# A change to a kernel

A Trainium2 kernel in raw Bass. Each change is traced through the code before it is run; then its result is given, and at the end why.

## The inputs

From the reference program:

~~~python
kernel_name = 'mk_prb_d1_jaxref_r4_9f1a00'
~~~

The reference program's inputs, by name, type and shape:

~~~text
L0_attn_x: float32 [4, 1024, 256]
L0_attn_miu_x: float32 [1, 1, 256]
L0_attn_lambda_: float32 [5, 1, 1, 256]
L0_attn_A_lora: float32 [256, 160]
L0_attn_B_lora: float32 [5, 32, 256]
L0_attn_td_miu: float32 [1, 1, 256]
L0_attn_td_A: float32 [256, 64]
L0_attn_td_B: float32 [64, 256]
L0_attn_u: float32 [4, 64]
L0_attn_Wr: float32 [256, 256]
L0_attn_Wk: float32 [256, 256]
L0_attn_Wv: float32 [256, 256]
L0_attn_Wg: float32 [256, 256]
L0_attn_Wo: float32 [256, 256]
L0_attn_gn_gamma: float32 [256]
L0_attn_gn_beta: float32 [256]
L0_ffn_w_gate: float32 [704, 256]
L0_ffn_w_up: float32 [704, 256]
L0_ffn_w_down: float32 [256, 704]
~~~

## The kernel

This version passes the check below. Parts that the changes do not touch are left out, as marked.

~~~python
from contextlib import ExitStack
import concourse.bass as bass
from concourse import mybir
F32 = mybir.dt.float32
F32R = mybir.dt.float32r
I32 = mybir.dt.int32
U32 = mybir.dt.uint32
ALU = mybir.AluOpType
ACT = mybir.ActivationFunctionType
AX = mybir.AxisListType
P = 128
B, T, C = 4, 1024, 256
L = 128
CHUNKS = T // L
HALVES = C // P
HS = 64
H = C // HS
UNITS = B * H
N = B * L
R_LORA, TD_R, MIXES = 32, 64, 5
I = 704
BLOCK = 16
HI = I // 2
NB = HI // BLOCK
MASKED = 5
KT = -(-I // P)
REST = I - (KT - 1) * P
PIECE = I
GU_PIECES = 2 * C * I // P // PIECE
PIECES = 3 * C * I // P // PIECE
GU_TILES = 2 * I // P
LEVELS = [1 << n for n in range(7)]
W_MIX, K_MIX, V_MIX, R_MIX, G_MIX = range(MIXES)
LN_EPS = 1e-5
GN_EPS = 1e-5 * H
MAGIC = 1.5 * 2.0 ** 22
BELOW = 1.0 - 2.0 ** -24
EXPONENT = 0x7F800000
MIU_X, LAMBDA, TD_MIU, U_BONUS, GAMMA, BETA = 0, 2, 12, 14, 16, 18
VECS = 20
HBS = HALVES * B
DT_AT = {m: 2 * HBS * L - 2 * HBS * L // m for m in LEVELS + [L]}
MASK_AT = {m: L - L // m for m in LEVELS}
class Count:
    def __init__(self):
        self.n, self.base, self.per_step, self.step = 0, 0, 0, 0
    def next_step(self, step):
        if isinstance(step, int) and step == 1:
            self.base = self.n
        else:
            self.per_step = self.per_step or self.n
        self.n, self.step = 0, step - 1
    def one(self):
        self.n += 1
        return 1
    def total(self):
        return self.step * self.per_step + (self.base + self.n)
def through(step, n=1):
    return step * n + n
def before(step, n=1):
    return step * n
def later(step):
    return not isinstance(step, int) or step > 0
def bcast(ap, n):
    shape = list(ap.shape) + [n]
    return ap.unsqueeze(len(ap.shape)).broadcast_to(shape)
def build(nc, x, vecs, w_lora, b_lora, td_a, td_b, w_proj, w_gu, w_dn, ident, masks, head_ones, out):
    with ExitStack() as ctx:
        def sb(name, shape, dt=F32):
            return ctx.enter_context(nc.sbuf_tensor(name, shape, dt))
        consts = sb("consts", [P, 2 * HALVES + P])
# ... lines 72 to 113 left out
        rk = ee[:].rearrange("p h (b t) -> p (h b) t", b=B)
        bon = sb("bon", [P, B, H])
# ... lines 116 to 128 left out
        def in_raw(width):
            nonlocal end
            end += width
            return raw[:, end - width:end]
# ... lines 133 to 137 left out
        pair = [ctx.enter_context(nc.psum_tensor(f"pair{n}", [P, 1024], F32)) for n in range(2)]
        ft = ctx.enter_context(nc.psum_tensor("ft", [P, 1024], F32))
        gu = ctx.enter_context(nc.psum_tensor("gu", [P, 1024], F32))
        dn = ft[:, 768:1024]
        def sem(name):
            return ctx.enter_context(nc.semaphore(name))
# ... lines 144 to 146 left out
        s_kmm, s_vmm, s_rmm, s_gmm, s_bonmm = sem("s_kmm"), sem("s_vmm"), sem("s_rmm"), sem("s_gmm"), sem("s_bonmm")
        s_lev, s_tk, s_ymm, s_kv, s_tyn, s_omm = sem("s_lev"), sem("s_tk"), sem("s_ymm"), sem("s_kv"), sem("s_tyn"), sem("s_omm")
        s_gu, s_trh, s_dn, s_wt = sem("s_gu"), sem("s_trh"), sem("s_dn"), sem("s_wt")
        s_res, s_xnt, s_lh, s_xqt, s_tdh, s_dec = sem("s_res"), sem("s_xnt"), sem("s_lh"), sem("s_xqt"), sem("s_tdh"), sem("s_dec")
        s_k, s_v, s_r, s_g, s_ktok, s_z0 = sem("s_k"), sem("s_v"), sem("s_r"), sem("s_g"), sem("s_ktok"), sem("s_z0")
        s_sg, s_hxt, s_wev, s_keep = sem("s_sg"), sem("s_hxt"), sem("s_wev"), sem("s_keep")
        s_init, s_lnvar, s_xn, s_xm, s_mix, s_tree = sem("s_init"), sem("s_lnvar"), sem("s_xn"), sem("s_xm"), sem("s_mix"), sem("s_tree")
        s_bon, s_rup, s_msk, s_y, s_gnvar, s_state = sem("s_bon"), sem("s_rup"), sem("s_msk"), sem("s_y"), sem("s_gnvar"), sem("s_state")
        s_xql, s_wlo, s_lhi, s_llo, s_bhi, s_blo = sem("s_xql"), sem("s_wlo"), sem("s_lhi"), sem("s_llo"), sem("s_bhi"), sem("s_blo")
        s_z, s_xqn, s_att, s_hm, s_hqn, s_fo, s_wq = sem("s_z"), sem("s_xqn"), sem("s_att"), sem("s_hm"), sem("s_hqn"), sem("s_fo"), sem("s_wq")
        s_clear, s_pinit, s_dx, s_xx, s_rk, s_kup, s_vb = sem("s_clear"), sem("s_pinit"), sem("s_dx"), sem("s_xx"), sem("s_rk"), sem("s_kup"), sem("s_vb")
        s_lnr, s_yn, s_xq, s_hx, s_wsc = sem("s_lnr"), sem("s_yn"), sem("s_xq"), sem("s_hx"), sem("s_wsc")
        dve_own, act_own, pool_own = sem("dve_own"), sem("act_own"), sem("pool_own")
        dve_did, act_did, pool_did = Count(), Count(), Count()
        x_v = x.rearrange("b (c t) k -> c t b k", t=L)
        out_v = out.rearrange("b (c t) k -> c t b k", t=L)
        CONST_LOADS = 11
# ... lines 164 to 167 left out
        GU_GROUPS = len(weight_groups)
# ... lines 169 to 173 left out
        def _(sp):
            def load(step):
                if later(step):
                    sp.wait_ge(s_res, before(step))
                    sp.wait_ge(s_xn, before(step))
                sp.dma_start(xl[:], x_v[step]).then_inc(s_xl, 16)
            def store(step):
                sp.wait_ge(s_att, through(step))
                sp.wait_ge(s_fo, through(step, 4))
                sp.dma_start(out_v[step], ot).then_inc(s_store, 16)
# ... lines 184 to 196 left out
            sp.dma_start(masks_sb[:], masks).then_inc(s_raw, 16)
            sp.dma_start(consts[:, 0:2 * HALVES], head_ones).then_inc(s_raw, 16)
            load(1)
            load(2)
# ... lines 201 to 208 left out
        def _(pe):
            def head_transposes(step):
                pe.wait_ge(s_xn, through(step))
                for h in range(HALVES):
                    for b in range(B):
                        at = h * N + b * L
                        t = pe.transpose(pair[1][:, at:at + L], xn[:, b, h * P:(h + 1) * P], ident_sb)
                t.then_inc(s_txn, 1)
            def head_transposes_q(step):
                pe.wait_ge(s_xq, through(step))
                if later(step):
                    pe.wait_ge(s_hm, before(step, 8))
                else:
                    pe.wait_ge(s_wlo, GU_GROUPS)
                for h in range(HALVES):
                    for b in range(B):
                        at = h * N + b * L
                        t = pe.transpose(gu[:, at:at + L], xv[:, b * C + h * P:b * C + (h + 1) * P], ident_sb)
                t.then_inc(s_txq, 1)
            def mix(f, to):
                for h in range(HALVES):
                    for n, (ws, ls) in enumerate(((wblora_hi, lh_hi), (wblora_lo, lh_hi), (wblora_hi, lh_lo))):
                        mm = pe.matmul(to[:, h * N:(h + 1) * N], ws[:, f, h * P:(h + 1) * P], ls[:, f // 4, :], start=(n == 0), stop=(n == 2))
                mm.then_inc(s_miu, 1)
            def project(to, w, f):
                for h in range(HALVES):
                    for k in range(HALVES):
                        mm = pe.matmul(to[:, h * N:(h + 1) * N], wproj[:, w, k, h * P:(h + 1) * P], xx[:, f, k, :],
                                       start=(k == 0), stop=(k == HALVES - 1))
                return mm
            def gate_up(step, u):
                b, hh = u // 2, u % 2
                if u == 0:
                    pe.wait_ge(s_xql, through(step))
                else:
                    pe.wait_ge(s_hm, before(step, 8) + u)
                terms = [(k, xs, ws) for k in range(HALVES) for xs, ws in ((xqt_hi, wgu_hi), (xqt_hi, wgu_lo), (xqt_lo, wgu_hi))]
                for part in range(2):
                    c0 = part * I + hh * HI
                    for n, (k, xs, ws) in enumerate(terms):
                        mm = pe.matmul(gu[:, part * 512:part * 512 + HI], xs[:, k, b * L:(b + 1) * L], ws[:, k, c0:c0 + HI],
                                       start=(n == 0), stop=(n == len(terms) - 1))
                mm.then_inc(s_gu, 1)
            def hidden_transposes(step, b):
                pe.wait_ge(s_hx, before(step, 8) + 2 * b + 2)
                if b:
                    pe.wait_ge(s_fo, before(step, 4) + b)
                elif later(step):
                    pe.wait_ge(s_fo, before(step, 4))
                for t in range(KT):
                    w = P if t < KT - 1 else REST
                    tr = pe.transpose(ft[0:w, t * P:(t + 1) * P], hx[:, b % 2, t * P:t * P + w], ident_sb)
                tr.then_inc(s_trh, 1)
            def down(step, b):
                pe.wait_ge(s_hxt, before(step, 4) + b + 1)
                for t in range(KT):
                    w = P if t < KT - 1 else REST
                    mm = pe.matmul(dn, hxt[0:w, t, :], wdn[0:w, t, :], start=(t == 0), stop=(t == KT - 1))
                mm.then_inc(s_dn, 1)
            def level(step, n):
                m = LEVELS[n]
                if n == 0:
                    pe.wait_ge(s_g, through(step))
                    pe.wait_ge(s_rk, through(step))
                else:
                    pe.wait_ge(s_rup, before(step, 7) + n)
                    pe.wait_ge(s_kup, before(step, 7) + n)
                if n == 1:
                    pe.wait_ge(s_bon, through(step))
                if n >= 2 and n - 2 < MASKED:
                    pe.wait_ge(s_msk, before(step, MASKED) + n - 1)
                to = pair[n % 2]
                for hb in range(HBS):
                    for q in range(2):
                        rows = slice(q * HS, q * HS + HS)
                        odd = rr[rows, hb].rearrange("p (n two m) -> p n two m", two=2, m=m)[:, :, 1, :]
                        c0 = (q * HBS + hb) * HS
                        mm = pe.matmul(to[:, c0:c0 + HS].rearrange("p (n m) -> p n m", m=m), kk[rows, hb, :], odd, start=True, stop=True)
                mm.then_inc(s_lev, 1)
            def weight_transposes(g):
                pieces, tiles = weight_groups[g]
                pe.wait_ge(s_wsc, pieces)
                if 2 <= g < GU_GROUPS:
                    pe.wait_ge(s_wev, g - 1)
                    pe.wait_ge(s_wlo, g - 1)
                if g > GU_GROUPS:
                    pe.wait_ge(s_wev, g)
                to = ft if g % 2 or g >= GU_GROUPS else gu
                for slot, (c0, w) in enumerate(tiles):
                    t = pe.transpose(to[0:w, slot * P:(slot + 1) * P], raw[:, c0:c0 + w], ident_sb)
                t.then_inc(s_wt, 1)
            def y_transposes(step):
                pe.wait_ge(s_yn, through(step))
                for hb in range(HBS):
                    h, b = hb // B, hb % B
                    t = pe.transpose(pair[0][:, hb * P:(hb + 1) * P], yy[:, b, h * P:(h + 1) * P], ident_sb)
                t.then_inc(s_tyn, 1)
            def output_projection(step):
                pe.wait_ge(s_z, through(step))
                for b in range(B):
                    for k in range(HALVES):
                        mm = pe.matmul(pair[1][:, b * C:(b + 1) * C], zz[:, k, b * L:(b + 1) * L], wproj[:, 4, k, :],
                                       start=(k == 0), stop=(k == HALVES - 1))
                mm.then_inc(s_omm, 1)
            def recurrence(step, more=True):
                pe.wait_ge(s_keep, through(step, 2))
                pe.wait_ge(s_rup, through(step, 7))
                pe.wait_ge(s_kup, through(step, 7))
                if later(step):
                    pe.wait_ge(s_state, before(step))
                for hb in range(HBS):
                    if hb == HBS // 2 and more:
                        head_transposes(step + 1)
                    h, b = hb // B, hb % B
                    to, n = pair[0][:, hb * P:(hb + 1) * P], b * HALVES + h
                    pe.matmul(to, att[:, hb, :], vz[:, n, 0:2, :].rearrange("p q j -> p (q j)"), start=True, stop=False)
                    pe.matmul(to, att[:, HBS + hb, :], vz[:, n, 1:3, :].rearrange("p q j -> p (q j)"), start=False, stop=False)
                    mm = pe.matmul(to, rr[:, hb, :], state[:, hb, :], start=False, stop=True)
                mm.then_inc(s_ymm, 1)
            def front(step, tail=True):
                prev = step - 1
# ... lines 330 to 341 left out
                for t in range(2):
                    for k in range(HALVES):
                        mm = pe.matmul(pair[0][:, t * N:(t + 1) * N], walora[:, k, t * P:(t + 1) * P], xmt[:, k, :],
                                       start=(k == 0), stop=(k == HALVES - 1))
                mm.then_inc(s_lora, 1)
                if tail:
                    pe.wait_ge(s_ktok, through(prev))
                    for hb in range(HBS):
                        h, b = hb // B, hb % B
                        mm = pe.matmul(pair[1][:, hb * P:(hb + 1) * P].rearrange("p (q j) -> p q j", q=2), ktok[:, hb, :], vv[:, b * HALVES + h], start=True, stop=True)
                    mm.then_inc(s_kv, 1)
                    down(prev, 1)
                pe.wait_ge(s_llo, through(step))
# ... lines 355 to 364 left out
                for k in range(HALVES):
                    mm = pe.matmul(pair[0][:, 0:N], wtda[:, k, :], xx[:, W_MIX, k, :], start=(k == 0), stop=(k == HALVES - 1))
                mm.then_inc(s_tda, 1)
                pe.wait_ge(s_mix, before(step, 5) + 2)
                mix(V_MIX, pair[1])
# ... lines 370 to 375 left out
                for h in range(HALVES):
                    mm = pe.matmul(pair[1][:, h * N:(h + 1) * N], wtdb[:, h * P:(h + 1) * P], tdh[:], start=True, stop=True)
                mm.then_inc(s_wmm, 1)
                if not tail:
                    weight_transposes(0)
                    weight_transposes(1)
                if tail:
# ... lines 383 to 385 left out
                    gate_up(prev, 6)
                pe.wait_ge(s_dec, through(step))
                mix(R_MIX, pair[1])
                if tail:
                    pe.wait_ge(s_z0, through(prev))
                else:
                    pe.wait_ge(s_k, through(step))
                pe.wait_ge(s_xx, before(step, 5) + 3)
                for b in range(B):
                    for k in range(HALVES):
                        mm = pe.matmul(pair[0][:, b * C:(b + 1) * C], xx[:, V_MIX, k, b * L:(b + 1) * L], wproj[:, 1, k, :],
                                       start=(k == 0), stop=(k == HALVES - 1))
                mm.then_inc(s_vmm, 1)
                if tail:
                    pe.wait_ge(s_mix, before(step, 5) + 4)
                    output_projection(prev)
                    gate_up(prev, 7)
                pe.wait_ge(s_v, through(step))
                mix(G_MIX, pair[0])
                if not tail:
                    weight_transposes(2)
                if tail:
                    pe.wait_ge(s_att, through(prev))
                else:
                    pe.wait_ge(s_mix, before(step, 5) + 4)
                pe.wait_ge(s_xx, before(step, 5) + 4)
                project(pair[1], 2, R_MIX).then_inc(s_rmm, 1)
                head_transposes_q(step)
                pe.wait_ge(s_mix, before(step, 5) + 5)
                pe.wait_ge(s_xx, before(step, 5) + 5)
                project(pair[0], 3, G_MIX).then_inc(s_gmm, 1)
                if tail:
                    hidden_transposes(prev, 3)
            def finish(step):
                recurrence(step, more=False)
                down(step, 0)
                gate_up(step, 4)
                hidden_transposes(step, 1)
                down(step, 1)
                gate_up(step, 5)
                gate_up(step, 6)
                gate_up(step, 7)
                hidden_transposes(step, 2)
                y_transposes(step)
                down(step, 2)
                hidden_transposes(step, 3)
                output_projection(step)
                down(step, 3)
            def levels(step, more=True, tail=True):
                level(step, 0)
                for hb in range(HBS):
                    c0 = 2 * (hb // B)
                    mm = pe.matmul(pair[1][:, hb * P:(hb + 1) * P], rk[:, hb, :], consts[:, c0:c0 + P], start=True, stop=True)
                mm.then_inc(s_bonmm, 1)
                level(step, 1)
                gate_up(step, 0)
                level(step, 2)
                gate_up(step, 1)
                level(step, 3)
                gate_up(step, 2)
                level(step, 4)
                gate_up(step, 3)
                level(step, 5)
                if tail:
                    down(step - 1, 3)
                level(step, 6)
                if not tail:
                    weight_transposes(GU_GROUPS)
                    weight_transposes(GU_GROUPS + 1)
                    pe.wait_ge(s_wev, len(weight_groups))
                hidden_transposes(step, 0)
            pe.wait_ge(s_const, 16 * CONST_LOADS)
            head_transposes(0)
            pe.wait_ge(s_blo, 1)
            front(0, tail=False)
            levels(0, tail=False)
            front(1)
            levels(1)
            with pe.Fori(2, CHUNKS - 1) as step:
                front(step)
# ... lines 466 to 470 left out
        def _(act):
            def head_xnt(step):
                act.wait_ge(s_txn, through(step))
                if later(step):
                    act.wait_ge(s_xx, before(step, 5))
                    act.wait_ge(s_xm, before(step))
                    act.copy(xnt[:, :, 0:1], xnt[:, :, L:L + 1]).then_inc(act_own, act_did.one())
                    act.wait_ge(act_own, act_did.total())
                act.copy(xnt0, pair[1][:].rearrange("p (n t) -> p n t", t=L)).then_inc(s_xnt, 1)
            def head_xqt(step):
                act.wait_ge(s_txq, through(step))
                if later(step):
                    act.wait_ge(s_gu, before(step, 8))
                act.copy(xqt_hi[:], gu[:].rearrange("p (h n) -> p h n", h=HALVES)).then_inc(s_xqt, 1)
            def head_xn(step):
                act.wait_ge(s_lnr, through(step))
                if later(step):
                    act.wait_ge(s_txn, before(step))
                    act.wait_ge(s_xqn, before(step))
                for b in range(B):
                    ins = act.activation(xn[:, b, :], xl[:, b, :], ACT.Identity, bias=lns[:, 2, b:b + 1], scale=lns[:, 3, b:b + 1])
                    if b < B - 1:
                        ins.then_inc(act_own, act_did.one())
                ins.then_inc(s_xn, 1)
            def keep_block(step, n):
                m = LEVELS[n]
                act.wait_ge(s_msk, through(step, MASKED))
                act.wait_ge(s_lev, before(step, 7) + n + 1)
                for pair_of in range(L // (2 * m)):
                    keys, queries = slice(2 * m * pair_of, 2 * m * pair_of + m), slice(2 * m * pair_of + m, 2 * m * (pair_of + 1))
                    src = pair[n % 2][keys].rearrange("p (u n m) -> p u n m", u=UNITS, m=m)[:, :, pair_of, :]
                    ins = act.copy(att[keys, :, queries], src)
                    if pair_of < L // (2 * m) - 1:
                        ins.then_inc(act_own, act_did.one())
                ins.then_inc(s_keep, 1)
            def weight_copy(g):
                _, tiles = weight_groups[g]
                act.wait_ge(s_wt, g + 1)
                src, n = (ft if g % 2 or g >= GU_GROUPS else gu), len(tiles) // 2
                if g < GU_GROUPS:
                    act.copy(wgu_hi[:, :, 4 * g * P:(4 * g + n) * P].rearrange("p h (j c) -> p j h c", c=P),
                             src[:, 0:2 * n * P].rearrange("p (j h c) -> p j h c", h=HALVES, c=P)).then_inc(s_wev, 1)
                elif tiles[-1][1] == P:
                    act.copy(wdn[:, 0:n, :], src[:, 0:n * C].rearrange("p (t c) -> p t c", c=C)).then_inc(s_wev, 1)
                else:
                    act.copy(wdn[:, KT - n:KT - 1, :], src[:, 0:(n - 1) * C].rearrange("p (t c) -> p t c", c=C)).then_inc(act_own, act_did.one())
                    act.copy(wdn[0:REST, KT - 1, :], src[0:REST, (n - 1) * C:n * C]).then_inc(s_wev, 1)
            def silu(step, u):
                act.wait_ge(s_gu, before(step, 8) + u + 1)
                if u >= 2:
                    act.wait_ge(s_hm, before(step, 8) + u - 1)
                elif later(step):
                    act.wait_ge(s_hm, before(step, 8))
                act.activation(sg[:, u % 2, :], gu[:, 0:HI], ACT.Silu).then_inc(s_sg, 1)
            def hidden(step, b):
                act.wait_ge(s_trh, before(step, 4) + b + 1)
                if b:
                    act.wait_ge(s_dn, before(step, 4) + b)
                elif later(step):
                    act.wait_ge(s_dn, before(step, 4))
                act.copy(hxt[:, 0:KT - 1, :], ft[:, 0:(KT - 1) * P].rearrange("p (t n) -> p t n", n=P)).then_inc(act_own, act_did.one())
                act.copy(hxt[0:REST, KT - 1, :], ft[0:REST, (KT - 1) * P:KT * P]).then_inc(s_hxt, 1)
            def both(ap):
                return ap.rearrange("p (h n) -> p h n", h=HALVES)
            def affine(step):
                act.wait_ge(s_tyn, through(step))
                if later(step):
                    act.wait_ge(s_omm, before(step))
                for h in range(HALVES):
                    ins = act.activation(zz[:, h, :], pair[0][:, h * N:(h + 1) * N], ACT.Identity,
                                         bias=vec[:, BETA + h:BETA + h + 1], scale=vec[:, GAMMA + h:GAMMA + h + 1])
                    if h == 0:
                        ins.then_inc(act_own, act_did.one())
                ins.then_inc(s_z0, 1)
            def front(step, tail=True):
                prev = step - 1
                if tail:
# ... lines 548 to 572 left out
                if later(step):
                    act.wait_ge(s_state, before(step))
                    act.wait_ge(s_kup, before(step, 7))
                    act.wait_ge(s_rup, before(step, 7))
                    act.wait_ge(s_dec, before(step))
                for h in range(HALVES):
                    act.activation(ee[:, h, :], pair[1][:, h * N:(h + 1) * N], ACT.Exp,
                                   bias=vec[:, TD_MIU + h:TD_MIU + h + 1]).then_inc(act_own, act_did.one())
                act.wait_ge(act_own, act_did.total())
                act.activation(dt[:, 0:HBS * L], ee[:].rearrange("p h n -> p (h n)"), ACT.Exp, scale=-1.0).then_inc(s_dec, 1)
                if not tail:
                    weight_copy(0)
# ... lines 585 to 601 left out
                act.copy(fo[:], xl[:]).then_inc(s_res, 1)
                act.wait_ge(s_rmm, through(step))
                if later(step):
                    act.wait_ge(s_ymm, before(step))
                act.copy(rr[:], pair[1][:].rearrange("p (n t) -> p n t", t=L)).then_inc(s_r, 1)
                head_xqt(step)
                act.wait_ge(s_gmm, through(step))
                if later(step):
                    act.wait_ge(s_z, before(step))
                act.activation(gg[:], both(pair[0][:]), ACT.Silu).then_inc(s_g, 1)
                if tail:
                    hidden(prev, 3)
            def finish(step):
                silu(step, 4)
                hidden(step, 1)
                silu(step, 5)
                silu(step, 6)
                silu(step, 7)
                hidden(step, 2)
                affine(step)
                hidden(step, 3)
            def levels(step, more=True, tail=True):
                silu(step, 0)
                silu(step, 1)
                silu(step, 2)
                silu(step, 3)
                keep_block(step, 5)
                keep_block(step, 6)
                if not tail:
                    weight_copy(GU_GROUPS)
                    weight_copy(GU_GROUPS + 1)
                hidden(step, 0)
                if more:
                    head_xn(step + 1)
                    head_xnt(step + 1)
# ... lines 637 to 655 left out
        def _(v):
            def quantise_scale(src, vbuf, sc):
                blocks = src.rearrange("p (n k) -> p n k", k=BLOCK)
                v.tensor_reduce(sc[:, 0, :], blocks, AX.X, ALU.max, apply_absolute_value=True).then_inc(dve_own, dve_did.one())
                v.wait_ge(dve_own, dve_did.total())
                v.tensor_scalar(sc[:, 0, :], sc[:, 0, :], 1.0 / 6.0, 1e-12, ALU.mult, ALU.max).then_inc(dve_own, dve_did.one())
                v.wait_ge(dve_own, dve_did.total())
                v.reciprocal(sc[:, 1, :], sc[:, 0, :]).then_inc(dve_own, dve_did.one())
                v.wait_ge(dve_own, dve_did.total())
                v.tensor_tensor(vbuf.rearrange("p (n k) -> p n k", k=BLOCK), blocks, bcast(sc[:, 1, :], BLOCK), ALU.mult).then_inc(dve_own, dve_did.one())
            def quantise_round(vbuf, mbuf):
                v.wait_ge(dve_own, dve_did.total())
                v.tensor_scalar(mbuf.bitcast(I32), vbuf.bitcast(I32), EXPONENT, None, ALU.bitwise_and).then_inc(dve_own, dve_did.one())
                v.wait_ge(dve_own, dve_did.total())
                v.tensor_scalar(mbuf, mbuf, 1.0, MAGIC, ALU.max, ALU.mult).then_inc(dve_own, dve_did.one())
                v.wait_ge(dve_own, dve_did.total())
                return v.scalar_tensor_tensor(vbuf, vbuf, BELOW, mbuf, ALU.mult, ALU.add)
            def weight_piece(n):
                if n == 0:
                    v.wait_ge(s_raw, 64)
                if n >= 2:
                    v.wait_ge(s_wsc, n - 1)
                vbuf, mbuf = (yy[:].rearrange("p b c -> p (b c)")[:, 0:PIECE], ktok[:].rearrange("p n i -> p (n i)")[:, 0:PIECE]) if n % 2 else (hv[:, 0:2].rearrange("p u c -> p (u c)"), hmg[:].rearrange("p u c -> p (u c)"))
                quantise_scale(raw[:, n * PIECE:(n + 1) * PIECE], vbuf, wsc[:, n % 2])
                quantise_round(vbuf, mbuf).then_inc(s_wq, 1)
            def combine(st, o, count, eps, sign=1):
                m, var, d = o[:, 0, :], o[:, 1, :], o[:, 2, :]
                v.tensor_tensor(m, st[:, :, 1], st[:, :, 4], ALU.add).then_inc(dve_own, dve_did.one())
                v.tensor_tensor(d, st[:, :, 1], st[:, :, 4], ALU.subtract).then_inc(dve_own, dve_did.one())
                v.tensor_tensor(var, st[:, :, 2], st[:, :, 5], ALU.add).then_inc(dve_own, dve_did.one())
                v.wait_ge(dve_own, dve_did.total())
                v.tensor_scalar(m, m, 0.5 * sign, None, ALU.mult).then_inc(dve_own, dve_did.one())
                v.tensor_tensor(d, d, d, ALU.mult).then_inc(dve_own, dve_did.one())
                v.wait_ge(dve_own, dve_did.total())
                v.scalar_tensor_tensor(var, d, count / 4.0, var, ALU.mult, ALU.add).then_inc(dve_own, dve_did.one())
                v.wait_ge(dve_own, dve_did.total())
                return v.tensor_scalar(var, var, 1.0 / count, eps, ALU.mult, ALU.add)
            def weight_low(g):
                v.wait_ge(s_wev, g + 1)
                src, n = (ft if g % 2 else gu), len(weight_groups[g][1]) // 2
                at = (slice(None), slice(None), slice(4 * g * P, (4 * g + n) * P))
                v.tensor_tensor(wgu_lo[at].rearrange("p h (j c) -> p j h c", c=P), src[:, 0:2 * n * P].rearrange("p (j h c) -> p j h c", h=HALVES, c=P),
                                wgu_hi[at].rearrange("p h (j c) -> p j h c", c=P).bitcast(F32), ALU.subtract).then_inc(s_wlo, 1)
            def head_stats(step):
                v.wait_ge(s_xl, through(step, 16))
                for b in range(B):
                    v.bn_stats(lnst[:, b, :], xl[:, b, :]).then_inc(dve_own, dve_did.one())
                v.wait_ge(dve_own, dve_did.total())
                combine(lnst, lns, C, LN_EPS, sign=-1).then_inc(s_lnvar, 1)
            def head_quant(step):
                v.wait_ge(s_xn, through(step))
                if later(step):
                    v.wait_ge(s_txq, before(step))
                quantise_scale(xn[:].rearrange("p b c -> p (b c)"), xv[:], xsc)
                quantise_round(xv[:], xmg[:]).then_inc(s_xqn, 1)
            def shift_mix(step):
                v.wait_ge(s_dx, through(step))
                if later(step):
                    v.wait_ge(s_lora, before(step))
                for h in range(HALVES):
                    ins = v.scalar_tensor_tensor(xmt[:, h, :].rearrange("p (b t) -> p b t", b=B), dxt[:, h, :].rearrange("p (b t) -> p b t", b=B),
                                                 vec[:, MIU_X + h:MIU_X + h + 1], xnt0[:, h * B:(h + 1) * B, :], ALU.mult, ALU.add)
                    if h == 0:
                        ins.then_inc(dve_own, dve_did.one())
                ins.then_inc(s_xm, 1)
            def split_hidden(step):
                v.wait_ge(s_lhi, through(step))
                if later(step):
                    v.wait_ge(s_miu, before(step, 5))
                v.tensor_tensor(lh_lo[:], lh[:], lh_hi[:].bitcast(F32), ALU.subtract).then_inc(s_llo, 1)
            def stream(step, f, n, src):
                v.wait_ge(s_miu, before(step, 5) + n + 1)
                if n == 0 and later(step):
                    v.wait_ge(s_gmm, before(step))
                for h in range(HALVES):
                    lam = vec[:, LAMBDA + 2 * f + h:LAMBDA + 2 * f + h + 1]
                    ins = v.scalar_tensor_tensor(xx[:, f, h, :], src[:, h * N:(h + 1) * N], lam, dxt[:, h, :], ALU.add, ALU.mult)
                    if h == 0:
                        ins.then_inc(dve_own, dve_did.one())
                ins.then_inc(s_mix, 1)
            def ffn_product(step, u):
                v.wait_ge(s_sg, before(step, 8) + u + 1)
                if u >= 4:
                    v.wait_ge(s_hx, before(step, 8) + u - 3)
                elif later(step):
                    v.wait_ge(s_hx, before(step, 8) + u - 3)
                else:
                    v.wait_ge(s_wsc, PIECES)
                v.tensor_tensor(hv[:, u % 4, :], gu[:, 512:512 + HI], sg[:, u % 2, :], ALU.mult).then_inc(s_hm, 1)
            def ffn_scale(step, u):
                v.wait_ge(s_hm, before(step, 8) + u + 1)
                if u >= 2:
                    v.wait_ge(s_hx, before(step, 8) + u - 1)
                elif later(step):
                    v.wait_ge(s_hx, before(step, 8) + u - 1)
                quantise_scale(hv[:, u % 4, :], hv[:, u % 4, :], hsc[:, u % 2])
            def ffn_round(step, u):
                quantise_round(hv[:, u % 4, :], hmg[:, u % 2, :]).then_inc(s_hqn, 1)
            def ffn_unit(step, u):
                ffn_product(step, u)
                ffn_scale(step, u)
                ffn_round(step, u)
            def add_down(step, b):
                v.wait_ge(s_dn, before(step, 4) + b + 1)
                v.wait_ge(s_res, through(step))
                to = fo if b < B - 1 else ot
                if b == B - 1:
                    v.wait_ge(s_att, through(step))
                v.tensor_tensor(to[:, b, :], dn, to[:, b, :], ALU.add).then_inc(s_fo, 1)
            def rescale_queries(step, n):
                m = LEVELS[n]
                v.wait_ge(s_lev, before(step, 7) + n + 1)
                if n:
                    v.wait_ge(s_rup, before(step, 7) + n)
                over = dt[:, DT_AT[m]:DT_AT[m] + HBS * L // m].rearrange("p (n k two) -> p n k two", n=HBS, two=2)[:, :, :, 0]
                r = rr[:].rearrange("p n (k two m) -> p n k two m", two=2, m=m)[:, :, :, 1, :]
                if m > 1:
                    v.tensor_tensor(r, r, bcast(over, m), ALU.mult).then_inc(s_rup, 1)
                else:
                    v.tensor_tensor(r[:, :, :, 0], r[:, :, :, 0], over, ALU.mult).then_inc(s_rup, 1)
            def keep_level(step, n):
                m = LEVELS[n]
                nb = L // (2 * m)
                v.wait_ge(s_pinit, 1)
                v.wait_ge(s_lev, before(step, 7) + n + 1)
                if n:
                    v.wait_ge(s_msk, before(step, MASKED) + n)
                elif later(step):
                    v.wait_ge(s_ymm, before(step))
                to = att[:].rearrange("p u (n two m) -> p u n two m", two=2, m=m)
                data = pair[n % 2][:].rearrange("p (u n m) -> p u n m", u=UNITS, m=m)
                mask = masks_sb[:, MASK_AT[m]:MASK_AT[m] + nb]
                mask = mask.unsqueeze(1).broadcast_to([P, UNITS, nb])
                if m > 1:
                    ins = v.copy_predicated(to[:, :, :, 1, :], bcast(mask, m), data)
                else:
                    ins = v.copy_predicated(to[:, :, :, 1, 0], mask, data[:, :, :, 0])
                ins.then_inc(s_msk, 1)
            def y_bonus(step):
                v.wait_ge(s_ymm, through(step))
                v.wait_ge(s_vb, through(step))
                if later(step):
                    v.wait_ge(s_tyn, before(step))
                v.tensor_tensor(yy[:].rearrange("p b (h j) -> p h b j", j=P), pair[0][:].rearrange("p (h b j) -> p h b j", b=B, j=P),
                                vb.rearrange("p b (h j) -> p h b j", j=P), ALU.add).then_inc(s_y, 1)
            def y_stats(step):
                v.wait_ge(s_y, through(step))
                for u in range(UNITS):
                    b, h = u // H, u % H
                    v.bn_stats(gnst[:, u, :], yy[:, b, h * HS:(h + 1) * HS]).then_inc(dve_own, dve_did.one())
                v.wait_ge(dve_own, dve_did.total())
                combine(gnst, gns, HS, GN_EPS).then_inc(s_gnvar, 1)
            def gated(step):
                v.wait_ge(s_z0, through(step))
                v.tensor_tensor(zz[:], zz[:], gg[:], ALU.mult).then_inc(s_z, 1)
            def add_attention(step):
                v.wait_ge(s_omm, through(step))
                v.wait_ge(s_fo, before(step, 4) + 3)
                if later(step):
                    v.wait_ge(s_store, before(step, 16))
                v.tensor_tensor(ot, pair[1][:].rearrange("p (b c) -> p b c", b=B), fo[:], ALU.add).then_inc(s_att, 1)
            def front(step, tail=True):
# ... lines 818 to 824 left out
                if tail:
# ... lines 826 to 831 left out
                    v.wait_ge(s_kv, through(prev))
                    chunk = dt[:, DT_AT[L]:DT_AT[L] + HBS]
                    v.tensor_tensor(state[:], state[:], bcast(chunk, P), ALU.mult).then_inc(dve_own, dve_did.one())
                    v.wait_ge(dve_own, dve_did.total())
                    for q in range(2):
                        rows = slice(q * HS, q * HS + HS)
                        kv = pair[1][rows, :].rearrange("p (n j) -> p n j", j=P)[:, :, q * HS:(q + 1) * HS]
                        own = state[rows, :, q * HS:(q + 1) * HS]
                        ins = v.tensor_tensor(own, kv, own, ALU.add)
                        if q == 0:
                            ins.then_inc(dve_own, dve_did.one())
                    ins.then_inc(s_state, 1)
                stream(step, W_MIX, 0, pair[0])
                stream(step, K_MIX, 1, pair[1])
                if tail:
                    add_down(prev, 1)
                    ffn_unit(prev, 5)
                else:
                    weight_piece(2)
                stream(step, V_MIX, 2, pair[1])
                if not tail:
                    weight_piece(3)
                head_quant(step)
                if tail:
                    gated(prev)
                    add_down(prev, 2)
                stream(step, R_MIX, 3, pair[1])
                if not tail:
                    weight_low(0)
                    weight_low(1)
                if tail:
                    ffn_unit(prev, 6)
                    add_attention(prev)
                stream(step, G_MIX, 4, pair[0])
                if not tail:
                    weight_low(2)
                if tail:
                    ffn_unit(prev, 7)
                v.wait_ge(s_dec, through(step))
                for m in LEVELS:
                    two = dt[:, DT_AT[m]:DT_AT[m] + HBS * L // m].rearrange("p (n two) -> p n two", two=2)
                    ins = v.tensor_tensor(dt[:, DT_AT[2 * m]:DT_AT[2 * m] + HBS * L // (2 * m)], two[:, :, 0], two[:, :, 1], ALU.mult)
                    if m < LEVELS[-1]:
                        ins.then_inc(dve_own, dve_did.one())
                        v.wait_ge(dve_own, dve_did.total())
                ins.then_inc(s_tree, 1)
                if not tail:
                    weight_piece(4)
                    weight_piece(5)
                v.wait_ge(s_r, through(step))
                v.wait_ge(s_k, through(step))
                if later(step):
                    v.wait_ge(s_bonmm, before(step))
                v.tensor_tensor(rk, pair[1][:].rearrange("p (n t) -> p n t", t=L), kk[:], ALU.mult).then_inc(s_rk, 1)
                v.wait_ge(s_xqt, through(step))
                v.tensor_tensor(xqt_lo[:], gu[:].rearrange("p (h n) -> p h n", h=HALVES), xqt_hi[:].bitcast(F32), ALU.subtract).then_inc(s_xql, 1)
            def finish(step):
                y_bonus(step)
                add_down(step, 0)
                y_stats(step)
                ffn_unit(step, 4)
                add_down(step, 1)
                ffn_unit(step, 5)
                ffn_unit(step, 6)
                ffn_unit(step, 7)
                gated(step)
                add_down(step, 2)
                add_attention(step)
                add_down(step, 3)
            def levels(step, more=True, tail=True):
                v.wait_ge(s_tree, through(step))
                rescale_queries(step, 0)
                v.wait_ge(s_bonmm, through(step))
                if later(step):
                    v.wait_ge(s_vb, before(step))
                v.tensor_copy(bon[:].rearrange("p b (h q) -> p h b q", q=2), pair[1][:].rearrange("p (h b c) -> p h b c", h=HALVES, b=B)[:, :, :, 0:2]).then_inc(s_bon, 1)
                keep_level(step, 0)
                rescale_queries(step, 1)
                keep_level(step, 1)
                ffn_product(step, 0)
                ffn_scale(step, 0)
                rescale_queries(step, 2)
                ffn_round(step, 0)
                keep_level(step, 2)
                ffn_product(step, 1)
                rescale_queries(step, 3)
                ffn_scale(step, 1)
                keep_level(step, 3)
                ffn_product(step, 2)
                rescale_queries(step, 4)
                ffn_round(step, 1)
                keep_level(step, 4)
                ffn_product(step, 3)
                rescale_queries(step, 5)
                if more:
                    head_stats(step + 1)
                if tail:
                    add_down(step - 1, 3)
                rescale_queries(step, 6)
                ffn_scale(step, 2)
                ffn_round(step, 2)
                ffn_scale(step, 3)
                ffn_round(step, 3)
            v.wait_ge(s_pinit, 1)
            head_stats(0)
            v.wait_ge(s_const, 16 * CONST_LOADS)
            v.wait_ge(s_raw, 64)
            for h in range(HALVES):
                v.tensor_scalar(bonus_w[:, h, :], bonus_w[:, h, :], vec[:, U_BONUS + h:U_BONUS + h + 1], None, ALU.mult).then_inc(dve_own, dve_did.one())
            v.wait_ge(s_bhi, 1)
            v.tensor_tensor(wblora_lo[:], wblora, wblora_hi[:].bitcast(F32), ALU.subtract).then_inc(s_blo, 1)
# ... lines 943 to 956 left out
        def _(pool):
            def head_rstd(step):
                pool.wait_ge(s_lnvar, through(step))
                pool.tensor_tensor(lns[:, 3, :], lns[:, 1, :], expo[:, 0:B], ALU.pow).then_inc(pool_own, pool_did.one())
                pool.wait_ge(pool_own, pool_did.total())
                pool.tensor_tensor(lns[:, 2, :], lns[:, 0, :], lns[:, 3, :], ALU.mult).then_inc(s_lnr, 1)
            def head_scale(step):
                pool.wait_ge(s_xqn, through(step))
                pool.tensor_tensor(xv[:], xv[:], xmg[:], ALU.subtract).then_inc(pool_own, pool_did.one())
                pool.wait_ge(pool_own, pool_did.total())
                q3 = xv[:].rearrange("p (n k) -> p n k", k=BLOCK)
                pool.tensor_tensor(q3, q3, bcast(xsc[:, 0, :], BLOCK), ALU.mult).then_inc(s_xq, 1)
            def shift(step):
                pool.wait_ge(s_xnt, through(step))
                if later(step):
                    pool.wait_ge(s_xm, before(step))
                    pool.wait_ge(s_mix, before(step, 5))
                pool.tensor_tensor(dxt[:].rearrange("p h (b t) -> p (h b) t", b=B), xnt[:, :, 0:L], xnt0, ALU.subtract).then_inc(s_dx, 1)
            def add_x(step, f, n):
                pool.wait_ge(s_mix, before(step, 5) + n + 1)
                x3 = xx[:, f].rearrange("p h (b t) -> p (h b) t", b=B)
                pool.tensor_tensor(x3, x3, xnt0, ALU.add).then_inc(s_xx, 1)
            def scale_hidden(step, u):
                pool.wait_ge(s_hqn, before(step, 8) + u + 1)
                if u % 2 == 0 and u >= 4:
                    pool.wait_ge(s_trh, before(step, 4) + u // 2 - 1)
                elif u % 2 == 0 and later(step):
                    pool.wait_ge(s_trh, before(step, 4))
                to = hx[:, (u // 2) % 2, (u % 2) * HI:(u % 2 + 1) * HI]
                pool.tensor_tensor(to, hv[:, u % 4, :], hmg[:, u % 2, :], ALU.subtract).then_inc(pool_own, pool_did.one())
                pool.wait_ge(pool_own, pool_did.total())
                to = to.rearrange("p (n k) -> p n k", k=BLOCK)
                pool.tensor_tensor(to, to, bcast(hsc[:, u % 2, 0, :], BLOCK), ALU.mult).then_inc(s_hx, 1)
            def scale_weights(n):
                pool.wait_ge(s_wq, n + 1)
                piece = raw[:, n * PIECE:(n + 1) * PIECE]
                vbuf, mbuf = (yy[:].rearrange("p b c -> p (b c)")[:, 0:PIECE], ktok[:].rearrange("p n i -> p (n i)")[:, 0:PIECE]) if n % 2 else (hv[:, 0:2].rearrange("p u c -> p (u c)"), hmg[:].rearrange("p u c -> p (u c)"))
                pool.tensor_tensor(piece, vbuf, mbuf, ALU.subtract).then_inc(pool_own, pool_did.one())
                pool.wait_ge(pool_own, pool_did.total())
                blocks = piece.rearrange("p (n k) -> p n k", k=BLOCK)
                pool.tensor_tensor(blocks, blocks, bcast(wsc[:, n % 2, 0, :], BLOCK), ALU.mult).then_inc(s_wsc, 1)
            def rescale_keys(step, n):
                m = LEVELS[n]
                pool.wait_ge(s_lev, before(step, 7) + n + 1)
                if n:
                    pool.wait_ge(s_kup, before(step, 7) + n)
                over = dt[:, DT_AT[m]:DT_AT[m] + HBS * L // m].rearrange("p (n two) -> p n two", two=2)[:, :, 1]
                k = kk[:].rearrange("p b (n two m) -> p (b n) two m", two=2, m=m)[:, :, 0, :]
                if m > 1:
                    pool.tensor_tensor(k, k, bcast(over, m), ALU.mult).then_inc(s_kup, 1)
                else:
                    pool.tensor_tensor(k[:, :, 0], k[:, :, 0], over, ALU.mult).then_inc(s_kup, 1)
            def y_centre(step):
                y3 = yy[:].rearrange("p b (h j) -> p (b h) j", j=HS)
                pool.wait_ge(s_gnvar, through(step))
                pool.tensor_tensor(gns[:, 3, :], gns[:, 1, :], expo[:], ALU.pow).then_inc(pool_own, pool_did.one())
                pool.tensor_tensor(y3, y3, bcast(gns[:, 0, :], HS), ALU.subtract).then_inc(pool_own, pool_did.one())
            def y_scale(step):
                y3 = yy[:].rearrange("p b (h j) -> p (b h) j", j=HS)
                pool.wait_ge(pool_own, pool_did.total())
                pool.tensor_tensor(y3, y3, bcast(gns[:, 3, :], HS), ALU.mult).then_inc(s_yn, 1)
            def front(step, tail=True):
                prev = step - 1
                shift(step)
# ... lines 1021 to 1047 left out
            def finish(step):
                scale_hidden(step, 3)
                y_centre(step)
                y_scale(step)
                for u in range(4, 8):
                    scale_hidden(step, u)
            def levels(step, more=True, tail=True):
                pool.wait_ge(s_tree, through(step))
                pool.wait_ge(s_rk, through(step))
                rescale_keys(step, 0)
                rescale_keys(step, 1)
                rescale_keys(step, 2)
                scale_hidden(step, 0)
                rescale_keys(step, 3)
                pool.wait_ge(s_v, through(step))
                pool.wait_ge(s_bon, through(step))
                if later(step):
                    pool.wait_ge(s_y, before(step))
                pool.tensor_tensor(vb.rearrange("p b (h q j) -> p (b h) q j", h=HALVES, j=HS), vv,
                                   bcast(bon[:].rearrange("p b (h q) -> p (b h) q", q=2), HS), ALU.mult).then_inc(s_vb, 1)
                rescale_keys(step, 4)
                scale_hidden(step, 1)
                rescale_keys(step, 5)
                rescale_keys(step, 6)
                if more:
                    head_rstd(step + 1)
                scale_hidden(step, 2)
# ... lines 1075 to 1098 left out
def kernel(**inputs):
# ... lines 1100 to 1129 left out
    args = [nc.dram_tensor(f"in_{n}", v.shape, mybir.dt.from_np(v.dtype), kind="ExternalInput").ap() for n, v in arrays.items()]
    out = nc.dram_tensor("out", (B, T, C), F32, kind="ExternalOutput").ap()
# ... lines 1132 to 1135 left out
~~~

## The check

Each version is built for the chip and then run in the instruction-level simulator with its race detector on. The run must end, and the outputs must be finite and agree with the reference within bounds. A version can fail by a data race, a semaphore race, a deadlock, NaN or inf, wrong values, a read of memory that it has not written, or a refusal by the build. The simulator fills memory that was never written with NaN and refuses most reads of bytes that still belong to an earlier tile. The race detector takes semaphore waits and drains, with what follows from them, as order. Queue order serves between TensorE's matmuls and transposes, except in the row-tile case below; on another engine it does not order a compute instruction's write after an earlier compute instruction's read, whatever the distance. It also counts as data races, when nothing orders them, two engines on one PSUM bank and 32-partition quadrant, reads included; two matmuls from different row tiles of one tiling mode into one bank and quadrant; and two Pool instructions in which different Q7 cores both read or both write the same 16 partitions, the cores being counted from each operand's start partition. A wait on an engine's compute instruction covers its earlier compute instructions. Most reads of SBUF or PSUM bytes last written under another tensor's name are refused, padding included.

## Change 1, to the kernel above

~~~diff
--- before.py
+++ after.py
@@ -268,7 +268,7 @@
             def level(step, n):
                 m = LEVELS[n]
                 if n == 0:
-                    pe.wait_ge(s_g, through(step))
+                    pe.wait_ge(s_r, through(step))
                     pe.wait_ge(s_rk, through(step))
                 else:
                     pe.wait_ge(s_rup, before(step, 7) + n)
@@ -277,7 +277,7 @@
                     pe.wait_ge(s_bon, through(step))
                 if n >= 2 and n - 2 < MASKED:
                     pe.wait_ge(s_msk, before(step, MASKED) + n - 1)
-                to = pair[n % 2]
+                to = pair[1 - n % 2]
                 for hb in range(HBS):
                     for q in range(2):
                         rows = slice(q * HS, q * HS + HS)
@@ -414,8 +414,6 @@
                 pe.wait_ge(s_mix, before(step, 5) + 5)
                 pe.wait_ge(s_xx, before(step, 5) + 5)
                 project(pair[0], 3, G_MIX).then_inc(s_gmm, 1)
-                if tail:
-                    hidden_transposes(prev, 3)
             def finish(step):
                 recurrence(step, more=False)
                 down(step, 0)
@@ -433,11 +431,14 @@
                 down(step, 3)
             def levels(step, more=True, tail=True):
                 level(step, 0)
+                pe.wait_ge(s_g, through(step))
                 for hb in range(HBS):
                     c0 = 2 * (hb // B)
-                    mm = pe.matmul(pair[1][:, hb * P:(hb + 1) * P], rk[:, hb, :], consts[:, c0:c0 + P], start=True, stop=True)
+                    mm = pe.matmul(pair[0][:, hb * P:(hb + 1) * P], rk[:, hb, :], consts[:, c0:c0 + P], start=True, stop=True)
                 mm.then_inc(s_bonmm, 1)
                 level(step, 1)
+                if tail:
+                    hidden_transposes(step - 1, 3)
                 gate_up(step, 0)
                 level(step, 2)
                 gate_up(step, 1)
@@ -498,7 +499,7 @@
                 act.wait_ge(s_lev, before(step, 7) + n + 1)
                 for pair_of in range(L // (2 * m)):
                     keys, queries = slice(2 * m * pair_of, 2 * m * pair_of + m), slice(2 * m * pair_of + m, 2 * m * (pair_of + 1))
-                    src = pair[n % 2][keys].rearrange("p (u n m) -> p u n m", u=UNITS, m=m)[:, :, pair_of, :]
+                    src = pair[1 - n % 2][keys].rearrange("p (u n m) -> p u n m", u=UNITS, m=m)[:, :, pair_of, :]
                     ins = act.copy(att[keys, :, queries], src)
                     if pair_of < L // (2 * m) - 1:
                         ins.then_inc(act_own, act_did.one())
@@ -762,6 +763,15 @@
                 if b == B - 1:
                     v.wait_ge(s_att, through(step))
                 v.tensor_tensor(to[:, b, :], dn, to[:, b, :], ALU.add).then_inc(s_fo, 1)
+            def decay_tree(step):
+                v.wait_ge(s_dec, through(step))
+                for m in LEVELS:
+                    two = dt[:, DT_AT[m]:DT_AT[m] + HBS * L // m].rearrange("p (n two) -> p n two", two=2)
+                    ins = v.tensor_tensor(dt[:, DT_AT[2 * m]:DT_AT[2 * m] + HBS * L // (2 * m)], two[:, :, 0], two[:, :, 1], ALU.mult)
+                    if m < LEVELS[-1]:
+                        ins.then_inc(dve_own, dve_did.one())
+                        v.wait_ge(dve_own, dve_did.total())
+                ins.then_inc(s_tree, 1)
             def rescale_queries(step, n):
                 m = LEVELS[n]
                 v.wait_ge(s_lev, before(step, 7) + n + 1)
@@ -783,7 +793,7 @@
                 elif later(step):
                     v.wait_ge(s_ymm, before(step))
                 to = att[:].rearrange("p u (n two m) -> p u n two m", two=2, m=m)
-                data = pair[n % 2][:].rearrange("p (u n m) -> p u n m", u=UNITS, m=m)
+                data = pair[1 - n % 2][:].rearrange("p (u n m) -> p u n m", u=UNITS, m=m)
                 mask = masks_sb[:, MASK_AT[m]:MASK_AT[m] + nb]
                 mask = mask.unsqueeze(1).broadcast_to([P, UNITS, nb])
                 if m > 1:
@@ -860,29 +870,27 @@
                     weight_low(0)
                     weight_low(1)
                 if tail:
-                    ffn_unit(prev, 6)
+                    ffn_product(prev, 6)
+                    decay_tree(step)
                     add_attention(prev)
+                    ffn_scale(prev, 6)
+                    ffn_round(prev, 6)
                 stream(step, G_MIX, 4, pair[0])
-                if not tail:
+                if tail:
+                    ffn_product(prev, 7)
+                    ffn_scale(prev, 7)
+                else:
                     weight_low(2)
-                if tail:
-                    ffn_unit(prev, 7)
-                v.wait_ge(s_dec, through(step))
-                for m in LEVELS:
-                    two = dt[:, DT_AT[m]:DT_AT[m] + HBS * L // m].rearrange("p (n two) -> p n two", two=2)
-                    ins = v.tensor_tensor(dt[:, DT_AT[2 * m]:DT_AT[2 * m] + HBS * L // (2 * m)], two[:, :, 0], two[:, :, 1], ALU.mult)
-                    if m < LEVELS[-1]:
-                        ins.then_inc(dve_own, dve_did.one())
-                        v.wait_ge(dve_own, dve_did.total())
-                ins.then_inc(s_tree, 1)
-                if not tail:
+                    decay_tree(step)
                     weight_piece(4)
                     weight_piece(5)
-                v.wait_ge(s_r, through(step))
+                v.wait_ge(s_rmm, through(step))
                 v.wait_ge(s_k, through(step))
                 if later(step):
                     v.wait_ge(s_bonmm, before(step))
                 v.tensor_tensor(rk, pair[1][:].rearrange("p (n t) -> p n t", t=L), kk[:], ALU.mult).then_inc(s_rk, 1)
+                if tail:
+                    ffn_round(prev, 7)
                 v.wait_ge(s_xqt, through(step))
                 v.tensor_tensor(xqt_lo[:], gu[:].rearrange("p (h n) -> p h n", h=HALVES), xqt_hi[:].bitcast(F32), ALU.subtract).then_inc(s_xql, 1)
             def finish(step):
@@ -904,7 +912,7 @@
                 v.wait_ge(s_bonmm, through(step))
                 if later(step):
                     v.wait_ge(s_vb, before(step))
-                v.tensor_copy(bon[:].rearrange("p b (h q) -> p h b q", q=2), pair[1][:].rearrange("p (h b c) -> p h b c", h=HALVES, b=B)[:, :, :, 0:2]).then_inc(s_bon, 1)
+                v.tensor_copy(bon[:].rearrange("p b (h q) -> p h b q", q=2), pair[0][:].rearrange("p (h b c) -> p h b c", h=HALVES, b=B)[:, :, :, 0:2]).then_inc(s_bon, 1)
                 keep_level(step, 0)
                 rescale_queries(step, 1)
                 keep_level(step, 1)
~~~

### Trace

1. Hunks in order.
- PE `level`, n == 0: the wait on `s_g` becomes a wait on `s_r`; `s_rk` stays.
- PE `level`: target becomes `pair[1 - n % 2]`, so even levels go to `pair[1]` and odd levels to `pair[0]`.
- PE `front`: `hidden_transposes(prev, 3)` (writes `ft`, increments `s_trh`) is removed.
- PE `levels`: a wait on `s_g` precedes the bonus matmuls, which now write `pair[0]`; `hidden_transposes(step - 1, 3)` is placed after `level(step, 1)`.
- ACT `keep_block` and DVE `keep_level`: source becomes `pair[1 - n % 2]`.
- DVE `decay_tree`: the tree over `dt` becomes a function (`s_dec`, `s_tree`, `dve_own`).
- DVE `front`: units 6 and 7 are split, the tree moves earlier, the wait before the `rk` product changes from `s_r` to `s_rmm`, and `ffn_round(prev, 7)` moves after that product.
- DVE `levels`: the `bon` copy reads `pair[0]`.

2. The changed wait before the `rk` product. `pair[1]` is `[P, 1024]` F32, 4096 bytes per partition, two banks on all four quadrants. The writer is `project(pair[1], 2, R_MIX).then_inc(s_rmm, 1)`. Two readers follow:
- ACT: `act.wait_ge(s_rmm, through(step))`, then `act.copy(rr[:], pair[1][:]...).then_inc(s_r, 1)`.
- DVE: `v.tensor_tensor(rk, pair[1][:]..., kk[:], ALU.mult).then_inc(s_rk, 1)`.

Both read the whole tensor. In the passing version `v.wait_ge(s_r, through(step))` put the DVE read after the ACT read. The DVE now waits on `s_rmm`, the same increment that releases ACT. Read-after-write against TensorE still holds.

3. Does another DVE wait order the product after ACT's copy at step 0 (`tail=False`, `through(0)` = 1)? From `stream(0, G_MIX, 4, pair[0])` on, the DVE waits ahead of the product, those on `dve_own` aside, are these:
- `stream(0, G_MIX, 4, pair[0])` waits `s_miu` >= 5. That comes from `mix(G_MIX, pair[0])`, which PE issues before `project(pair[1], 2, R_MIX)`.
- `weight_low(2)` waits `s_wev` >= 3, from ACT's `weight_copy(2)`. That call is not printed. The printed lines from `act.copy(fo[:], xl[:])` to the end of ACT's `front` hold no `weight_copy`, and PE's `head_transposes_q(0)` waits `s_wlo` >= `GU_GROUPS` inside `front`. The call therefore lies before the `rr` copy in ACT's stream.
- `decay_tree(0)` waits `s_dec` >= 1, incremented earlier on ACT than the copy.
- `weight_piece(4)` and `weight_piece(5)` wait `s_wsc` >= 3 and >= 4 from Pool's `scale_weights`, whose printed wait is on `s_wq` from the DVE. Pool's `front` is left out.
- `s_rmm` >= 1 is a PE increment. `s_k` >= 1 has no printed increment; PE waits on it before the V projection at step 0, so it precedes `s_rmm`.

None of these printed waits follows `s_r`.

4. Does ACT wait for the DVE product instead? Before its copy ACT waits on `s_rmm` and, for later steps, `s_ymm` >= `before(step)`. No printed ACT line waits on `s_rk`. PE waits on `s_rk` in `level(step, 0)`, which is after both reads. The reverse order is missing too.

5. A tail step, step 1. Between `stream(1, G_MIX, ...)` and the product stand `ffn_product(0, 7)`, which waits `s_sg` >= 8 and `s_hx` >= 4, and `ffn_scale(0, 7)`, which waits `s_hm` >= 8 and `s_hx` >= 6. Could `silu(0, 7)` come after the `rr` copy and supply the order? The printed tail of ACT's `front` after the copy has `head_xqt`, the `gg` activation and `hidden(prev, 3)`, with no `silu(prev, 7)`, so that call is earlier. `s_bonmm` >= 1 belongs to the previous step. The same holds for loop steps 2 to 6 and for step 7, so the gap recurs on every chunk.

6. Do two reads count? The check counts two engines on one PSUM bank and 32-partition quadrant as a data race, reads included. The Trainium skill, "PSUM — Partial Sum Buffer", states that a ScalarE read with a VectorE read of the same bank and quadrant raises the collision error and can return wrong data. The two reads of steps 2 to 5 cover identical banks and quadrants with no wait between them. This is a bank conflict, first reached at step 0.

7. `level(step, 0)` into `pair[1]`. The previous readers are ACT's copy and the DVE product. `pe.wait_ge(s_r, through(step))` and `pe.wait_ge(s_rk, through(step))` cover both. The operand `rr` is covered by `s_r`. `kk` is covered through `s_rk`, since the DVE waited on `s_k`.

8. Bonus matmuls into `pair[0]`. The last reader is ACT's Silu into `gg`, and the added `pe.wait_ge(s_g, through(step))` orders the write after it. `rk` is ready by `s_rk`. The DVE copy waits `s_bonmm`, and level 1, which overwrites `pair[0]`, waits `s_bon`.

9. Levels 2 to 6.
- Level 2 writes `pair[1]` after `s_msk` >= base + 1, which is `keep_level(0)`, the reader of `pair[1]`.
- Level 3 writes `pair[0]` after base + 2, which is `keep_level(1)`.
- Levels 4, 5 and 6 wait base + 3, + 4 and + 5 in the same pattern.
- `keep_block(5)` reads `pair[0]` after `s_msk` >= `through(step, 5)` and `s_lev` >= base + 6. `keep_block(6)` reads `pair[1]` after base + 7.
- `recurrence` waits `s_keep` >= `through(step, 2)` before it writes `pair[0]` or, by `head_transposes`, `pair[1]`.

Writers and readers use the same parity throughout, so the swap is consistent.

10. The moved `hidden_transposes(step - 1, 3)`, tested for a cycle at step 1. It waits `s_hx` >= 8 and `s_fo` >= 3.
- `s_fo` = 3 comes from `add_down(0, 2)` in the DVE's `front`.
- `s_hx` = 8 needs `scale_hidden(0, 7)`, which needs `ffn_round(0, 7)`. That call follows the product and needs nothing from PE's `levels`.
- ACT's `hidden(0, 3)` ends its `front` and waits `s_trh` >= 4. Its earlier `s_r` and `s_g` increments are what levels 0 and the bonus need.
- Level 1 needs `s_rup`, `s_kup` and `s_bon`. The DVE reaches `levels` after `s_xqt`, which ACT gives before `hidden`. Pool waits on `s_tree` and `s_rk`.
- `gate_up(1, 0)` follows the transposes, and `silu(1, 0)` follows `hidden`.

No cycle appears in the printed lines. `s_trh` keeps its order: b = 3 of the previous step, then b = 0.

11. Split units and the tree. `ffn_round` opens with `v.wait_ge(dve_own, dve_did.total())`, which covers the last multiply of `ffn_scale` whatever lies between them. The `dve_own` increments per step are unchanged in number: six in the tree, four per scale, two per round. The tree overwrites `dt`. The old readers include the DVE's state update and `rescale_*`, and ACT waited `s_state`, `s_kup` and `s_rup` before incrementing `s_dec`, which `decay_tree` waits on. `hmg[:, 1]` in round 7 is protected by `s_hx` >= base + 6 in `ffn_scale(prev, 7)`.

12. Weighing. The parity swap, the moved transposes and the reordered DVE work close on printed waits. No space is added, and no operand moves to an engine that cannot reach it. The one open fault is the pair of unordered reads of `pair[1]` by ACT and the DVE after `s_rmm`. The missing order exists on every schedule and is met in `front(0)`, before any tail code runs. The forecast is a data race of the PSUM bank-conflict kind.

Verdict before the run: it fails with a data race (chance of passing: 4 in 100).

### Result

The version failed with a data race.

~~~text
PsumBankConflict: PSUM bank conflict (core 0): DVE READ(pair1) and the earlier Activation READ(pair1) both use PSUM bank 2, partitions 0-31, and nothing orders them: the earlier instruction is Activation instruction #19 and engine DVE is only synchronized with Activation instructions through #17.
Prior Instruction I-2115 : ACT TensorCopy wait:S[s_rmm]>=1 out=[dt.float32@rr_set:[[1024, 128], [1, 1024]]] in=[dt.float32@pair1_set:[[1024, 128], [1, 1024]]]  update:S[s_r]++1
Current Instruction I-2720 : DVE TensorTensor wait:S[s_k]>=1 out=[dt.float32@ee_set:[[1024, 128], [1, 1024]]] in=[dt.float32@pair1_set:[[1024, 128], [1, 1024]], dt.float32@kk_set:[[1024, 128], [1, 1024]]] op=AluOpType.mult  update:S[s_rk]++1
~~~

## Trying a fix

Steps 2 to 6 found it: Activation #19, the `rr` copy (I-2115), and the DVE `rk` product (I-2720) both read `pair1`, bank 2, partitions 0-31. DVE is ordered only through Activation #17. Waiting on `s_r` supplies the missing order and still covers `s_rmm`.

~~~diff
--- before.py
+++ after.py
@@ -885,5 +885,5 @@
                     weight_piece(4)
                     weight_piece(5)
-                v.wait_ge(s_rmm, through(step))
+                v.wait_ge(s_r, through(step))
                 v.wait_ge(s_k, through(step))
                 if later(step):
~~~

The copy increments `s_r` on completion, so the product can no longer meet its read of either bank, at any step. No printed ACT wait before that copy needs `s_rk` or unit 7's rounding, so no cycle shows. Counts and space stay as they are. The remaining risk is a left-out wait in ACT's or Pool's `front` that depends on the postponed `ffn_round(prev, 7)`, or a fault of the reordering first reached at step 1. Chance of passing: 87 in 100.

The patched version passed the check.

The run confirms that waiting on `s_r` closes the race and that the other hunks pass together with it; none was tested alone, and the patched version was not run on a chip. The patch cures the fault. It gives up the early start of the `rk` product beside ACT's `rr` copy, an overlap the banks do not allow. No other printed place shows the same slip. The forecast named left-out `front` waits as a risk. Those lines are not printed here, so that no left-out wait stood in the way rests on the pass alone.

## Why change 1 failed

The rule comes from the check: two engines on one PSUM bank and 32-partition quadrant race, reads included, when nothing orders the one access against the other. One producer increment that releases both readers orders neither against the other. Before the change, `v.wait_ge(s_r, through(step))` kept the DVE read behind ACT's copy.

A chip would be harmed when the two reads are in one bank and quadrant at the same time: the Trainium skill, "PSUM — Partial Sum Buffer", states that a ScalarE read against a VectorE read in one bank and quadrant raises the collision error and mostly returns wrong data. This kernel on a chip: not run.

The trace in hindsight. Step 2 found the changed wait and step 6 applied the read-against-read rule; these two decided the case and hold. Step 3 placed `weight_copy(2)` and the `s_k` increment by inference, with Pool's `front` left out; the message settles that none of these waits reaches the copy. Steps 5 and 10 also rested partly on left-out `front` lines, and the message does not show the recurrence on later chunks. The trace named no second fault, and the patched version passed, which supports steps 7 to 11 in the simulator.

To carry over. When a wait is moved from one PSUM reader's semaphore back to the matmul's semaphore, list every engine that reads that bank and quadrant and check that some wait still orders the readers against each other.
